# A change to a kernel

A Trainium2 kernel in raw Bass. Each change is traced through the code before it is run; then its result is given, and at the end why.

## The inputs

From the reference program:

~~~python
kernel_name = 'mk_conv_preact_d4_conv_nchw256_r2_c52a7f'
~~~

The reference program's inputs, by name, type and shape:

~~~text
x: float32 [16, 128, 32, 32]
L0_conv_w_off: float32 [3, 128, 3, 3]
L0_conv_b_off: float32 [3]
L0_conv_w_dw: float32 [128, 1, 3, 3]
L0_conv_w_pw: float32 [128, 128, 1, 1]
L1_conv_off_w: float32 [18, 128, 3, 3]
L1_conv_off_b: float32 [18]
L1_conv_mod_w: float32 [9, 128, 3, 3]
L1_conv_mod_b: float32 [9]
L1_conv_w: float32 [128, 128, 3, 3]
L1_conv_b: float32 [128]
L2_conv_weight: float32 [128, 128, 3, 3]
L2_conv_bias: float32 [128]
L2_conv_r_matrix: float32 [128, 128, 3, 3]
L3_conv_proj_in_w: float32 [128, 128]
L3_conv_proj_in_b: float32 [128]
L3_conv_hk_dw_w: float32 [64, 1, 1, 7]
L3_conv_hk_dw_b: float32 [64]
L3_conv_hk_pw_w: float32 [40, 64]
L3_conv_hk_pw_b: float32 [40]
L3_conv_vk_dw_w: float32 [64, 1, 7, 1]
L3_conv_vk_dw_b: float32 [64]
L3_conv_vk_pw_w: float32 [40, 64]
L3_conv_vk_pw_b: float32 [40]
L3_conv_cb_w1: float32 [32, 64]
L3_conv_cb_b1: float32 [32]
L3_conv_cb_w2: float32 [64, 32]
L3_conv_cb_b2: float32 [64]
L3_conv_proj_out_w: float32 [128, 128]
L3_conv_proj_out_b: float32 [128]
~~~

## The kernel

This version passes the check below. Parts that the changes do not touch are left out, as marked.

~~~python
from contextlib import ExitStack
import concourse.bass as bass
from concourse import mybir
F32 = mybir.dt.float32
I32 = mybir.dt.int32
ALU = mybir.AluOpType
ACT = mybir.ActivationFunctionType
AX = mybir.AxisListType
C = 128
H = W = 32
N = H * W
HALF = 512
PAD = 2
PW = W + 2 * PAD
TILES = 8
STRIPS = 4
SW = W // STRIPS
K9 = 9
GROUP = 4
EPS = 1e-5
BR, BC = 10, 12
BLK = BR * BC
C2 = 64
TAPS = 5
LPAD = 3
LW = W + 2 * LPAD
V_B1, V_B2, V_BIN1, V_BIN2, V_BCB1, V_BCB2, V_BOUT, V_DWHB, V_DWVB = range(9)
V_DWH, V_DWV = 9, 16
V_KHB, V_KVB = 23, 28
V_DW0 = 33
V_N = 42
T_IOTA = 0
T_GAVG = T_IOTA + 32
T_ONES = T_GAVG + C
T_BLK = T_ONES + C
T_LIN = T_BLK + C
T_POS = T_LIN + 2 * TILES
T_EY = T_POS + 2 * TILES * K9
T_EX = T_EY + BR
T_SEL = T_EX + K9 * BC
T_ORG = T_SEL + 32
TAB_N = T_ORG + 2 * TILES
NEAR0, NEAR = 2.0, 1.0
EARLY, LATE = 6, 9
DVE_STEPS = 109
START_STEPS = 30
class Signal:
    def __init__(self, sem, per_pass, start=1):
        self.sem, self.per_pass, self.start = sem, per_pass, start
    def at(self, i, n):
        assert self.start or n
        return i * self.per_pass + n + self.start
class Own:
    def __init__(self, eng, steps, i):
        self.eng, self.steps, self.i, self.n = eng, steps, i, 0
    def finished(self, n):
        self.eng.wait_ge(self.steps.sem, self.steps.at(self.i, n))
    def step(self, ins):
        ins.then_inc(self.steps.sem, 1)
        self.n += 1
    def settle(self):
        self.eng.wait_ge(self.steps.sem, self.steps.at(self.i, self.n))
def conv_preact_kernel(nc, x_d, ident_d, tab_d, vec_d, offb_d, w0off_d, w0dw_pw_d, w1off_d, w1_d, w2_d, r2_d,
                       win_d, win2T_d, cb1T_d, cb2T_d, kh_d, kv_d, woT_d, out_d):
    PASSES = x_d.shape[0] // 2
    with ExitStack() as ctx:
        def sb(name, shape, dt=F32):
            return ctx.enter_context(nc.sbuf_tensor(name, shape, dt))
        def sem(name):
            return ctx.enter_context(nc.semaphore(name))
        signals = []
        def signal(name, per_pass):
            signals.append(Signal(sem(name), per_pass))
            return signals[-1]
# ... lines 75 to 83 left out
        w2 = sb("w2", [C, K9, C])
# ... lines 85 to 93 left out
        xin = [sb(f"xin{s}", [C, N]) for s in range(2)]
        x = [sb(f"x{s}", [C, N]) for s in range(2)]
        yout = [sb(f"yout{s}", [C, N]) for s in range(2)]
        xn = [sb(f"xn{s}", [C, PW, PW]) for s in range(2)]
        img = [sb(f"img{s}", [C, PW, PW]) for s in range(2)]
        gst = [sb(f"gst{s}", [C, 24]) for s in range(2)]
        om = [sb(f"om{s}", [C, 3, TILES, K9]) for s in range(2)]
        om0 = [sb(f"om0{s}", [C, 3, TILES]) for s in range(2)]
        mk = [sb(f"mk{s}", [C, TILES * K9]) for s in range(2)]
        xT = [sb(f"xT{s}", [C, TILES, C]) for s in range(2)]
# ... lines 104 to 107 left out
        neg_half = sb("neg_half", [C, 1])
        GTs = sb("GTs", [C, 2, N])
        GT = [GTs[:, b, :] for b in range(2)]
# ... lines 111 to 125 left out
        xc = sb("xc", [C, N])
        xm = q_strips[1]
        at = sb("at", [C, N])
        wss = sb("wss", [C, C])
        wo2 = xT[0][:, 0:2, :]
        st3 = sb("st3", [C, 5])
        ps = [ctx.enter_context(nc.psum_tensor(f"ps{b}", [C, HALF], F32)) for b in range(2)]
        psO = [ctx.enter_context(nc.psum_tensor(f"psO{b}", [C, 2, HALF], F32)) for b in range(2)]
        psT = ctx.enter_context(nc.psum_tensor("psT", [C, 2, HALF], F32))
        iota32 = tab[:, T_IOTA:T_IOTA + 32]
        gavg = tab[:, T_GAVG:T_GAVG + C]
        ones = tab[:, T_ONES:T_ONES + C]
        blk64 = tab[:, T_BLK:T_BLK + C]
# ... lines 139 to 150 left out
        stats_ready = signal("stats_ready", 8)
        group_ready = signal("group_ready", 8)
        var_ready = signal("var_ready", 8)
        rstd_ready = signal("rstd_ready", 8)
        affine_ready = signal("affine_ready", 8)
        xn_ready = signal("xn_ready", 8)
# ... lines 157 to 176 left out
        G_OWN = 1 + K9 * 4
# ... lines 178 to 186 left out
        STEPS = TILES * 3
        POOL_AT = (6, 10, 14, 18)
        N_OWN = 7
# ... lines 190 to 197 left out
        def first_step(layer, s):
            return (2 * TILES + STEPS * s) if layer else TILES * s
        P_X2, P_U, P_XC = 1, 3, 5
        P_MEAN = 7
        P_KERN = 9
        P_GATE = P_KERN + 4 * TAPS
        P_OUT = P_GATE + 2
# ... lines 205 to 207 left out
        l3_wss = signal("l3_wss", 1)
# ... lines 209 to 212 left out
        start_own = signal("start_own", START_STEPS)
        def inner(t):
            return t[:, PAD:PAD + H, PAD:PAD + W]
        def bank(m):
            return psO[(m - 1) // 2 % 2][:, (m - 1) % 2, :]
        def tiled(t, b):
            return t[:, :, 16 * b:16 * b + 16].rearrange("p r (j c) -> p j r c", c=SW)
        def wait_apart(eng, *waits):
            for signal, value in waits:
                eng.wait_ge(signal.sem, value)
            eng.sem_inc(passed[eng], 1)
        block = ctx.enter_context(nc.Block())
        @block.sync
        def _(sp):
            for s in range(2):
                sp.dma_start(xin[s][:], x_d[s, :, :]).then_inc(x_landed[s].sem, 16)
            for dst, src in ((tab, tab_d), (vec, vec_d), (w0off, w0off_d), (offb, offb_d), (pwT, w0dw_pw_d),
                             (ident, ident_d)):
                sp.dma_start(dst[:], src).then_inc(early_landed, 16)
            sp.dma_start(w2[:], w2_d).then_inc(w2_landed, 16)
            sp.dma_start(samp[:, 0:2, :].rearrange("p a b -> p (a b)")[:, 0:K9 * C], r2_d).then_inc(w2_landed, 16)
            for dst, src in ((w1off, w1off_d), (win, win_d), (win2T, win2T_d), (cb1T, cb1T_d), (cb2T, cb2T_d), (w1, w1_d),
                             (kh_w, kh_d), (kv_w, kv_d), (woT, woT_d)):
                sp.dma_start(dst[:], src).then_inc(late_landed, 16)
            def store(i, s):
                sp.wait_ge(y_ready.sem, y_ready.at(i, s + 1))
                sp.dma_start(out_d[2 * i + s, :, :], yout[s][:]).then_inc(y_stored[s].sem, 16)
            if PASSES > 1:
                with sp.Fori(0, PASSES - 1) as i:
                    for s in range(2):
                        sp.wait_ge(added.sem, added.at(i, s + 1))
                        sp.dma_start(xin[s][:], x_d[2 * i + 2 + s, :, :]).then_inc(x_landed[s].sem, 16)
                    for s in range(2):
                        store(i, s)
                    for s in range(2):
                        sp.wait_ge(y_stored[s].sem, y_stored[s].at(i, 16))
                        sp.sem_inc(yout_free.sem, 1)
            for s in range(2):
                store(PASSES - 1, s)
            for s in range(2):
                sp.wait_ge(y_stored[s].sem, y_stored[s].at(PASSES - 1, 16))
        @block.gpsimd
        def _(pool):
            for each in signals:
                pool.sem_inc(each.sem, each.start)
            for t in (xn[0], xn[1], img[0], img[1], x2p, ahp, u3):
                nc.gpsimd.memset(t[:], 0.0).then_inc(borders_zero, 1)
            nc.gpsimd.memset(neg_half[:], -0.5).then_inc(borders_zero, 1)
            pool.wait_ge(borders_zero, 8)
            with pool.Fori(0, PASSES) as i:
                for n in range(8):
                    g = gst[n % 2]
                    pool.wait_ge(var_ready.sem, var_ready.at(i, n + 1))
                    nc.gpsimd.tensor_tensor(out=g[:, 18:19], in0=g[:, 17:18], in1=neg_half[:],
                                            op=ALU.pow).then_inc(rstd_ready.sem, 1)
        @block.tensor
        def _(pe):
            mm = nc.tensor.matmul
            pe.wait_ge(early_landed, EARLY * 16)
            def group_mean(i, n):
                pe.wait_ge(stats_ready.sem, stats_ready.at(i, n + 1))
                mm(ps[n % 2][:, 0:2], gavg, gst[n % 2][:, 12:14], start=True, stop=True).then_inc(group_ready.sem, 1)
            def offset_parts(n, src, w):
                dst = psO[n % 2] if n >= 2 else psT
                for h in range(2):
                    for k in range(K9):
                        g = k % 4
                        last = mm(dst[32 * g:32 * g + 32, h, :], w[:, k, :], window(src)(h, k),
                                  start=(k < 4), stop=(k >= K9 - 4), skip_group_check=True)
                last.then_inc(parts_product.sem, 1)
            def offsets(i, n, m):
                s = n % 2
                pe.wait_ge(parts_ready.sem, parts_ready.at(i, n + 1))
                for t in range(TILES):
                    last = mm(ps[s][:, 4 + m * t:4 + m * t + m], off_parts[s][:, C * t:C * t + C],
                              tab[:, T_SEL:T_SEL + m], start=True, stop=True)
                last.then_inc(offs_ready.sem, 1)
            def image_T(s, finished):
                for q in range(TILES):
                    last = nc.tensor.transpose(psT[:, q // 4, C * (q % 4):C * (q % 4) + C],
                                               q_strips[s][:, C * q:C * q + C], ident[:])
                last.then_inc(finished.sem, 1)
            def conv(dst, wgt, rhs, between={}):
                for h in range(2):
                    for k in range(K9):
                        if (h, k) in between:
                            between[h, k]()
                        last = mm(dst[:, h, :], wgt[:, k, :], rhs(h, k), start=(k == 0), stop=(k == K9 - 1))
                last.then_inc(conv_ready.sem, 1)
            def window(src):
                return lambda h, k: src[:, PAD + 16 * h + k // 3 - 1:PAD + 16 * h + k // 3 + 15,
                                        PAD + k % 3 - 1:PAD + k % 3 - 1 + W]
# ... lines 305 to 373 left out
            def far(i, n):
                pe.wait_ge(far_input.sem, far_input.at(i, n + 1))
                mm(ps[n % 2][:, 2:3], ones, flagf[n % 2][:, 0:1], start=True, stop=True).then_inc(far_count.sem, 1)
            def start_means(j):
                for s in range(2):
                    group_mean(j, s)
            def start_parts(j, s):
                pe.wait_ge(xn_ready.sem, xn_ready.at(j, s + 1))
                if s:
                    pe.wait_ge(parts_ready.sem, parts_ready.at(j, 1))
                offset_parts(s, xn[s], w0off)
            def start_offsets(j):
                for s in range(2):
                    offsets(j, s, 3)
            def start_far(j):
                for s in range(2):
                    far(j, s)
            def one_pass(i, more):
# ... lines 392 to 418 left out
                for s in range(2):
# ... lines 420 to 438 left out
                    def samples(h, k):
                        return samp[:, k, HALF * h:HALF * h + HALF]
# ... lines 441 to 444 left out
                    else:
                        pe.wait_ge(added.sem, added.at(i, 3))
                        conv(psO[0], w1, samples, {(0, 4): lambda: group_mean(i, 4)})
                pe.wait_ge(xn_ready.sem, xn_ready.at(i, 5))
                conv(psO[1], w2, window(xn[0]), {(0, 6): lambda: group_mean(i, 5)})
                pe.wait_ge(xn_ready.sem, xn_ready.at(i, 6))
                conv(psO[0], w2, window(xn[1]), {(0, 6): lambda: group_mean(i, 6)})
                group_mean(i, 7)
                pe.wait_ge(xn_ready.sem, xn_ready.at(i, 8))
                pe.wait_ge(added.sem, added.at(i, 6))
                def img_rows(s, h):
                    return xn[s][:, PAD + 16 * h:PAD + 16 * h + 16, PAD:PAD + W]
                def product(m):
                    if m > 4:
                        pe.wait_ge(l3_act.sem, l3_act.at(i, m - 4))
                    return bank(m)
# ... lines 461 to 465 left out
                for h in range(2):
# ... lines 467 to 469 left out
                    last.then_inc(l3_product.sem, 1)
                def half(m, h, lhsT, rhs):
                    mm(product(m), lhsT, rhs[:, HALF * h:HALF * h + HALF], start=True, stop=True)\
                        .then_inc(l3_product.sem, 1)
                if more:
                    start_means(i + 1)
                for h in range(2):
                    pe.wait_ge(l3_act.sem, l3_act.at(i, P_U + h))
                    half(P_XC + h, h, cb2T[:], u3)
# ... lines 479 to 490 left out
                if more:
                    start_far(i + 1)
                pe.wait_ge(l3_wss.sem, l3_wss.at(i, 1))
                for h in range(2):
                    half(P_GATE + h, h, wss[:], xc)
                pe.wait_ge(l3_maps.sem, l3_maps.at(i, 2))
                pe.wait_ge(l3_act.sem, l3_act.at(i, P_GATE + 1))
                for s in range(2):
                    for h in range(2):
                        hh = slice(HALF * h, HALF * h + HALF)
                        mm(psO[s][:, h, :], woT[:, s, 0, :], sm[:, hh], start=True, stop=False)
                        last = mm(psO[s][:, h, :], wo2[:, s, :], at[:, hh], start=False, stop=True)
                    last.then_inc(l3_product.sem, 1)
            start_means(0)
            start_parts(0, 0)
            start_parts(0, 1)
            start_offsets(0)
            start_far(0)
            pe.wait_ge(late_landed, LATE * 16)
            mm(psT[:, 0, 0:C2], win[:], cb1T[:], start=True, stop=True).then_inc(prep, 1)
            mm(psT[0:C2, 1, 0:1], cb1T[:], vec[0:C2, V_BIN1:V_BIN1 + 1], start=True, stop=True).then_inc(prep, 1)
            pe.wait_ge(weights_ready, 2)
            pe.wait_ge(borders_zero, 8)
# ... lines 514 to 518 left out
        def _(act):
            def copy(out, in_):
                return nc.scalar.activation(out, in_, ACT.Copy)
            def dense(i, base, GTt, Gdr, smp):
                for t in range(TILES):
                    act.wait_ge(GTt.sem, GTt.at(i, base + t + 1))
                    if t >= 2:
                        act.wait_ge(smp.sem, smp.at(i, base + t - 1))
                    else:
                        act.wait_ge(smp.sem, smp.at(i, base))
                    copy(Gd[t % 2][:].rearrange("p q c -> p (q c)"),
                         psT[:].rearrange("p b c -> p (b c)")).then_inc(Gdr.sem, 1)
            def wide_windows(whole):
                return bass.AP(whole.tensor, whole.offset, [whole.ap[0], [SW, STRIPS], [PW, PW], [1, BC]])
            def normalise(i, n):
                s = n % 2
                act.wait_ge(affine_ready.sem, affine_ready.at(i, n + 1))
                src = (xin if n < 2 else x)[s]
                nc.scalar.activation(inner(xn[s]), src[:].rearrange("p (r c) -> p r c", c=W), ACT.Identity,
                                     bias=gst[s][:, 20:21], scale=gst[s][:, 19:20]).then_inc(xn_ready.sem, 1)
            def parts(i, n):
                s = n % 2
                act.wait_ge(parts_product.sem, parts_product.at(i, n + 1))
                for b in range(2):
                    last = copy(off_parts[s].rearrange("p (j b r c) -> p j b r c", b=2, j=STRIPS, c=SW)[:, :, b],
                                (psO[s] if n >= 2 else psT)[:, b, :].rearrange("p (r j c) -> p j r c", j=STRIPS, c=SW))
                last.then_inc(parts_ready.sem, 1)
            def start_normalise(j):
                for s in range(2):
                    normalise(j, s)
            def start_parts(j, s):
                act.wait_ge(xn_ready.sem, xn_ready.at(j, s + 1))
                copy(strip12[s][:], wide_windows(xn[s][:])).then_inc(wide_ready.sem, 1)
                parts(j, s)
            def start_masks(j):
                for s in range(2):
                    act.wait_ge(om_ready.sem, om_ready.at(j, s + 1))
                    nc.scalar.activation(mk[s][:, 0:TILES], om0[s][:, 2, :], ACT.Sigmoid).then_inc(mask_ready.sem, 1)
            def one_pass(i, more):
# ... lines 558 to 628 left out
                        act.sem_inc(g_xT.sem, 1)
                        act.sem_inc(g_Gd.sem, K9 * TILES)
                        act.sem_inc(g_smp_sb.sem, K9)
                for n in range(4, 8):
                    normalise(i, n)
                for h in range(2):
                    act.wait_ge(l3_product.sem, l3_product.at(i, P_X2 + h))
                    nc.scalar.activation(x2p[:, 16 * h:16 * h + 16, LPAD:LPAD + W],
                                         bank(P_X2 + h).rearrange("p (r c) -> p r c", c=W),
                                         ACT.Identity, bias=vec[:, V_BIN2:V_BIN2 + 1]).then_inc(l3_act.sem, 1)
                for h in range(2):
                    act.wait_ge(l3_product.sem, l3_product.at(i, P_U + h))
                    nc.scalar.activation(u3[0:C2, HALF * h:HALF * h + HALF], bank(P_U + h)[0:C2], ACT.Relu,
                                         bias=bu[:]).then_inc(l3_act.sem, 1)
                for h in range(2):
                    act.wait_ge(l3_product.sem, l3_product.at(i, P_XC + h))
                    nc.scalar.activation(xc[:, HALF * h:HALF * h + HALF], bank(P_XC + h), ACT.Identity,
                                         bias=vec[:, V_BCB2:V_BCB2 + 1]).then_inc(l3_act.sem, 1)
                for h in range(2):
                    act.wait_ge(l3_product.sem, l3_product.at(i, P_MEAN + h))
                    copy(xm[:, HALF * h:HALF * h + HALF], bank(P_MEAN + h)).then_inc(l3_act.sem, 1)
                if more:
                    start_normalise(i + 1)
                for v in range(2):
                    for h in range(2):
                        for t in range(TAPS):
# ... lines 655 to 657 left out
                            nc.scalar.activation(kern[:, t, HALF * h:HALF * h + HALF], bank(m), ACT.Tanh,
                                                 bias=vec[:, b:b + 1]).then_inc(l3_act.sem, 1)
                        if more and v == 0:
                            start_parts(i + 1, h)
                if more:
                    start_masks(i + 1)
                for h in range(2):
                    act.wait_ge(l3_product.sem, l3_product.at(i, P_GATE + h))
                    nc.scalar.activation(sg[:, HALF * h:HALF * h + HALF], bank(P_GATE + h), ACT.Sigmoid)\
                        .then_inc(l3_act.sem, 1)
                act.wait_ge(l3_csum.sem, l3_csum.at(i, 1))
                nc.scalar.activation(st3[:, 2:3], st3[:, 1:2], ACT.Sigmoid, scale=1.0 / N).then_inc(l3_csig.sem, 1)
            act.wait_ge(borders_zero, 8)
            start_normalise(0)
            start_parts(0, 0)
            start_parts(0, 1)
            start_masks(0)
# ... lines 675 to 679 left out
        def _(dve):
            v_ = nc.vector
            dve.wait_ge(early_landed, EARLY * 16)
            def weights():
                for k in range(K9):
                    v_.tensor_scalar(w0[:, k, :], pwT[:], vec[:, V_DW0 + k:V_DW0 + k + 1], None, ALU.mult)
                dve.wait_ge(w2_landed, 32)
                n2 = K9 * C
                f2 = w2[:].rearrange("p k o -> p (k o)")
                flat = samp[:].rearrange("p a b -> p (a b)")
                r2, sgn, t2, neg = (flat[:, n * n2:(n + 1) * n2] for n in range(4))
                v_.tensor_scalar(sgn, f2, 0.0, None, ALU.is_gt)
                v_.tensor_scalar(neg, f2, 0.0, None, ALU.is_lt)
                v_.tensor_scalar(t2, r2, 0.5, 0.7, ALU.is_gt, ALU.mult).then_inc(prep_dve, 1)
                dve.wait_ge(prep_dve, 1)
                v_.tensor_tensor(sgn, sgn, neg, ALU.subtract)
                v_.tensor_scalar(r2, r2, 0.5, 0.175, ALU.is_lt, ALU.mult).then_inc(prep_dve, 1)
                dve.wait_ge(prep_dve, 2)
                v_.tensor_tensor(t2, t2, r2, ALU.add).then_inc(prep_dve, 1)
                dve.wait_ge(prep_dve, 3)
                v_.tensor_tensor(t2, t2, sgn, ALU.mult).then_inc(prep_dve, 1)
                dve.wait_ge(prep_dve, 4)
                v_.scalar_tensor_tensor(f2, f2, 0.5, t2, ALU.mult, ALU.add).then_inc(weights_ready, 1)
            def stats(own, n, src):
                g = gst[n % 2]
                for h in range(2):
                    own.step(v_.bn_stats(g[:, 6 * h:6 * h + 6], src[:, HALF * h:HALF * h + HALF]))
                wait_apart(dve, (own.steps, own.steps.at(own.i, own.n)))
                own.step(v_.bn_aggr(g[:, 12:14], g[:, 0:12]))
                own.settle()
                v_.scalar_tensor_tensor(g[:, 13:14], g[:, 12:13], g[:, 12:13], g[:, 13:14], ALU.mult, ALU.add)\
                    .then_inc(stats_ready.sem, 1)
            def affine(own, n):
                g = gst[n % 2]
                dve.wait_ge(group_ready.sem, group_ready.at(own.i, n + 1))
                own.step(v_.tensor_copy(g[:, 14:16], ps[n % 2][:, 0:2]))
                own.settle()
                own.step(v_.scalar_tensor_tensor(g[:, 16:17], g[:, 14:15], g[:, 14:15], g[:, 15:16],
                                                 ALU.mult, ALU.subtract))
                own.settle()
                v_.tensor_scalar(g[:, 17:18], g[:, 16:17], -1.0, EPS, ALU.mult, ALU.add)\
                    .then_inc(var_ready.sem, 1)
                dve.wait_ge(rstd_ready.sem, rstd_ready.at(own.i, n + 1))
                own.step(v_.tensor_scalar(g[:, 19:20], g[:, 18:19], 1.0 / 9 if n // 2 == 1 else 1.0, None, ALU.mult))
                own.settle()
                v_.tensor_scalar(g[:, 20:21], g[:, 14:15], g[:, 19:20], -1.0, ALU.mult, ALU.mult)\
                    .then_inc(affine_ready.sem, 1)
            def hats_dense(s, settle, step, uv, mask, gain):
                h = hat[s]
                step(v_.tensor_tensor(h[:], iota32.unsqueeze(1).broadcast_to((C, 2 * TILES, 32)),
                                      uv.broadcast_to((C, 2 * TILES, 32)), ALU.subtract))
                settle()
                step(v_.scalar_tensor_tensor(h[:], h[:], -1.0, h[:], ALU.mult, ALU.max))
                settle()
                step(v_.tensor_scalar(h[:], h[:], 1.0, 0.0, ALU.subtract, ALU.min))
                settle()
                step(v_.scalar_tensor_tensor(h[:, TILES:], h[:, TILES:], gain, mask.broadcast_to((C, TILES, 32)),
                                             ALU.mult, ALU.mult))
                settle()
            def dense(i_, base, s, GTr, GTt):
                for t in range(TILES):
                    dve.wait_ge(GTt.sem, GTt.at(i_, base + (t - 1 if t >= 2 else 0)))
                    v_.tensor_tensor(GT[t % 2].rearrange("p (j a b) -> p j a b", j=STRIPS, b=SW),
                                     hat[s][:, t, :].unsqueeze(1).unsqueeze(3).broadcast_to((C, STRIPS, H, SW)),
                                     hat[s][:, TILES + t, :].rearrange("p (j b) -> p j b", b=SW).unsqueeze(2)
                                     .broadcast_to((C, STRIPS, H, SW)), ALU.mult).then_inc(GTr.sem, 1)
            def far_flag(own, s, offsets, reach):
                own.step(v_.tensor_reduce(out=flagf[s][:, 1:2], in_=offsets,
                                          op=ALU.max, axis=AX.X, apply_absolute_value=True))
                own.settle()
                v_.tensor_scalar(flagf[s][:, 0:1], flagf[s][:, 1:2], reach, None, ALU.is_gt)\
                    .then_inc(far_input.sem, 1)
            def load_flag(i, n):
                dve.wait_ge(far_count.sem, far_count.at(i, n + 1))
                v_.tensor_copy(flag[n % 2][:], ps[n % 2][:, 2:3]).then_inc(far_ready.sem, 1)
            def block_copy(i, o, b):
                dve.wait_ge(n_blkp.sem, n_blkp.at(i, o + 1))
                if o >= 2:
                    dve.wait_ge(n_smp.sem, n_smp.at(i, o - 1))
                v_.tensor_copy(xblk[b][:].rearrange("p h c -> p (h c)"), psT[0:BLK, 1, 0:2 * C])\
                    .then_inc(n_blk.sem, 1)
            def tile_order(s, src):
                return v_.tensor_copy(q_strips[s][:].rearrange("p (j r c) -> p j r c", j=STRIPS, c=SW),
                                      inner(src).rearrange("p r (j c) -> p j r c", c=SW))
            def start_stats(own):
                for s in range(2):
                    dve.wait_ge(x_landed[s].sem, x_landed[s].at(own.i, 16))
                    stats(own, s, xin[s])
            def start_affine(own):
                for s in range(2):
                    affine(own, s)
            def start_offsets(own):
                for s in range(2):
                    dve.wait_ge(offs_ready.sem, offs_ready.at(own.i, s + 1))
                    v_.tensor_tensor(om0[s][:].rearrange("p g t -> p t g"),
                                     ps[s][:, 4:4 + 3 * TILES].rearrange("p (t g) -> p t g", g=3),
                                     offb[:, 27:30].unsqueeze(1).broadcast_to((C, TILES, 3)), ALU.add)\
                        .then_inc(om_ready.sem, 1)
                    dve.wait_ge(om_ready.sem, om_ready.at(own.i, s + 1))
                    far_flag(own, s, om0[s][:, 0:2, :].rearrange("p g t -> p (g t)"), NEAR0)
# ... lines 780 to 792 left out
            def one_pass(i, more):
                own = Own(dve, dve_own, i)
                nxt = Own(dve, start_own, i + 1)
                def pool3(s, part):
                    if part == 0:
                        dve.wait_ge(xn_ready.sem, xn_ready.at(i, 3 + s))
                    else:
                        own.settle()
# ... lines 801 to 810 left out
                for s in range(2):
                    wait_apart(dve, (far_ready, far_ready.at(i, s + 1)))
                    far = dve.value_load(flag[s][0:1, 0:1])
                    with dve.If(far > 0):
                        dve.wait_ge(xn_ready.sem, xn_ready.at(i, s + 1))
                        tile_order(s, xn[s]).then_inc(strips_ready.sem, 1)
                        dense(i, TILES * s, s, GT_ready, GTt_ready)
# ... lines 818 to 846 left out
                for s in range(2):
# ... lines 848 to 861 left out
                        def gstep(ins):
                            ins.then_inc(g_own.sem, 1)
                            count[0] += 1
                        def gsettle():
                            v = g_own.at(i, G_OWN * s + count[0])
                            dve.wait_ge(g_own.sem, v if tap[0] is None else v + tap[0] * 4)
# ... lines 868 to 887 left out
                    with dve.Else():
                        cnt = [0]
                        def nstep(ins):
                            ins.then_inc(n_own.sem, 1)
                            cnt[0] += 1
                        def nsettle():
                            dve.wait_ge(n_own.sem, n_own.at(i, N_OWN * s + cnt[0]))
                        TK = TILES * K9
# ... lines 896 to 917 left out
                        for n in range(STEPS + 1):
                            if n < STEPS:
# ... lines 920 to 924 left out
                                v_.tensor_tensor(GT1[n % 2][:].rearrange("p k (a b) -> p k a b", b=BC),
                                                 hy[:, t, three, :].unsqueeze(3).broadcast_to((C, 3, BR, BC)),
                                                 hx[:, t, three, :].unsqueeze(2).broadcast_to((C, 3, BR, BC)),
                                                 ALU.mult).then_inc(n_GT.sem, 1)
                            if n:
                                block_copy(i, first_step(1, s) + n - 1, (n - 1) % 2)
# ... lines 931 to 940 left out
                    dve.wait_ge(added.sem, added.at(i, 3 + s))
                    stats(own, 4 + s, x[s])
                    affine(own, 4 + s)
                for s in range(2):
                    dve.wait_ge(conv_ready.sem, conv_ready.at(i, 5 + s))
                    v_.scalar_tensor_tensor(x[s][:], psO[1 - s][:].rearrange("p b c -> p (b c)"),
                                            vec[:, V_B2:V_B2 + 1], x[s][:], ALU.add, ALU.add).then_inc(added.sem, 1)
                    dve.wait_ge(added.sem, added.at(i, 5 + s))
                    stats(own, 6 + s, x[s])
                    affine(own, 6 + s)
                if more:
                    start_stats(nxt)
                def rows3(t, h):
                    return t[:, HALF * h:HALF * h + HALF].rearrange("p (r c) -> p r c", c=W)
                for v in range(2):
# ... lines 956 to 958 left out
                    def shifted(t, d, h, v=v):
                        return t[:, 16 * h:16 * h + 16, d:d + W] if v == 0 else t[:, 16 * h + d:16 * h + d + 16, :]
                    done = [own.n, own.n]
                    for h, d in [(h, n - 3 * h) for n in range(10) for h in range(2) if 0 <= n - 3 * h < 7]:
# ... lines 963 to 976 left out
                            done[h] = own.n
                        else:
                            ins.then_inc(l3_dw.sem, 1)
                        if more and (v, h, d) == (0, 0, 6):
                            start_affine(nxt)
                    if more and v == 1:
                        start_offsets(nxt)
                    for h in range(2):
# ... lines 985 to 999 left out
                        def term(t):
                            if t in (0, 4):
                                own.finished(pair_done)
                            dve.wait_ge(l3_act.sem, l3_act.at(i, P_KERN + TAPS * (2 * v + h) + t))
                            own.step(v_.scalar_tensor_tensor(terms[t], taps[t], 0.5 if t in (0, 4) else 1.0,
                                                             rows3(kern[:, t, :], h), ALU.mult, ALU.mult))
                            done[t] = own.n
                        def add(t):
                            own.finished(max(done["sum"] if t > 1 else done[0], done[t]))
                            if t == 4 and v == 1:
                                own.step(v_.scalar_tensor_tensor(out, out, 1.0, terms[t], ALU.mult, ALU.add,
                                                                 accum_out=st3[:, 3 * h:3 * h + 1]))
                            else:
                                own.step(v_.tensor_tensor(out, out, terms[t], ALU.add))
                            done["sum"] = own.n
# ... lines 1015 to 1018 left out
                        own.settle()
                own.step(v_.tensor_tensor(st3[:, 4:5], st3[:, 0:1], st3[:, 3:4], ALU.add))
                own.settle()
                v_.tensor_scalar(wss[:], blk64, st3[:, 4:5], 1.0 / N, ALU.mult, ALU.mult).then_inc(l3_wss.sem, 1)
                dve.wait_ge(l3_act.sem, l3_act.at(i, P_MEAN + 1))
                v_.scalar_tensor_tensor(tmp3, at[:], 1.0, xm[:], ALU.mult, ALU.mult, accum_out=st3[:, 1:2])\
                    .then_inc(l3_csum.sem, 1)
                if more:
                    start_hats(nxt, 0)
                dve.wait_ge(l3_act.sem, l3_act.at(i, P_GATE + 1))
                v_.tensor_tensor(sm, sg, xc[:], ALU.mult).then_inc(l3_maps.sem, 1)
                dve.wait_ge(l3_csig.sem, l3_csig.at(i, 1))
                v_.tensor_scalar(wo2, woT[:, :, 1, :], st3[:, 2:3], None, ALU.mult).then_inc(l3_maps.sem, 1)
                if more:
                    start_hats(nxt, 1)
# ... lines 1034 to 1038 left out
                        .then_inc(y_ready.sem, 1)
                assert own.n == DVE_STEPS and nxt.n == (START_STEPS if more else 0), (own.n, nxt.n)
            first = Own(dve, start_own, 0)
            start_stats(first)
            start_affine(first)
            weights()
            start_offsets(first)
            for s in range(2):
# ... lines 1047 to 1061 left out
    row, col = p // SW, p % SW
# ... lines 1063 to 1084 left out
    both = lambda v: np.concatenate([v, v])
    taps = lambda w: np.ascontiguousarray(w.transpose(1, 2, 3, 0).reshape(w.shape[1], K9, w.shape[0]))
    def diagonal(w):
        z = np.zeros((2, w.shape[0], 2, w.shape[1]), np.float32)
        z[0, :, 0] = w
        z[1, :, 1] = w
        return z.reshape(2 * w.shape[0], 2 * w.shape[1])
    def output_weights(w):
        z = np.zeros((2, C2, 2, 2, C), np.float32)
        for s in range(2):
            for m in range(2):
                z[s, :, s, m] = w[C2 * m:C2 * m + C2]
        return z.reshape(C, 2, 2, C)
    def strip(w, b):
        heads = np.arange(C2) // (C2 // 8)
        ws = np.stack([diagonal(w[heads * TAPS + t].T) for t in range(TAPS)], 1)
        return np.ascontiguousarray(ws), np.stack([both(b[heads * TAPS + t]) for t in range(TAPS)], 1)
# ... lines 1102 to 1135 left out
        "w2": taps(a["L2_conv_weight"]),
# ... lines 1137 to 1145 left out
def kernel(**inputs):
    import numpy as np
    import concourse.bacc as bacc
    from concourse.bass_utils import run_bass_kernel_spmd
    arrays = {k: np.ascontiguousarray(v) for k, v in layout({k: np.asarray(v) for k, v in inputs.items()}).items()}
    nc = bacc.Bacc("TRN2", target_bir_lowering=False, num_devices=1)
    args = [nc.dram_tensor(f"in_{k}", v.shape, mybir.dt.from_np(v.dtype), kind="ExternalInput").ap()
            for k, v in arrays.items()]
    out = nc.dram_tensor("out", arrays["x"].shape, F32, kind="ExternalOutput").ap()
    conv_preact_kernel(nc, *args, out)
    r = run_bass_kernel_spmd(nc, [{f"in_{k}": v for k, v in arrays.items()}], core_ids=[0])
    return r.results[0]["out"].reshape(inputs["x"].shape)
~~~

## The check

Each version is built for the chip and then run in the instruction-level simulator with its race detector on. The run must end, and the outputs must be finite and agree with the reference within bounds. A version can fail by a data race, a semaphore race, a deadlock, NaN or inf, wrong values, a read of memory that it has not written, or a refusal by the build. The simulator fills memory that was never written with NaN and refuses most reads of bytes that still belong to an earlier tile. The race detector takes semaphore waits and drains, with what follows from them, as order. Queue order serves between TensorE's matmuls and transposes, except in the row-tile case below; on another engine it does not order a compute instruction's write after an earlier compute instruction's read, whatever the distance. It also counts as data races, when nothing orders them, two engines on one PSUM bank and 32-partition quadrant, reads included; two matmuls from different row tiles of one tiling mode into one bank and quadrant; and two Pool instructions in which different Q7 cores both read or both write the same 16 partitions, the cores being counted from each operand's start partition. A wait on an engine's compute instruction covers its earlier compute instructions. Most reads of SBUF or PSUM bytes last written under another tensor's name are refused, padding included.

## Change 1, to the kernel above

~~~diff
--- before.py
+++ after.py
@@ -96,7 +96,8 @@
         yout = [sb(f"yout{s}", [C, N]) for s in range(2)]
         xn = [sb(f"xn{s}", [C, PW, PW]) for s in range(2)]
         img = [sb(f"img{s}", [C, PW, PW]) for s in range(2)]
-        gst = [sb(f"gst{s}", [C, 24]) for s in range(2)]
+        gst = [sb(f"gst{s}", [C, 21]) for s in range(2)]
+        gst0 = [sb(f"gst0{s}", [C, 21]) for s in range(2)]
         om = [sb(f"om{s}", [C, 3, TILES, K9]) for s in range(2)]
         om0 = [sb(f"om0{s}", [C, 3, TILES]) for s in range(2)]
         mk = [sb(f"mk{s}", [C, TILES * K9]) for s in range(2)]
@@ -126,7 +127,7 @@
         xc = sb("xc", [C, N])
         xm = q_strips[1]
         at = sb("at", [C, N])
-        wss = sb("wss", [C, C])
+        wss = xT[0][:, 2, :]
         wo2 = xT[0][:, 0:2, :]
         st3 = sb("st3", [C, 5])
         ps = [ctx.enter_context(nc.psum_tensor(f"ps{b}", [C, HALF], F32)) for b in range(2)]
@@ -213,6 +214,12 @@
         start_own = signal("start_own", START_STEPS)
         def inner(t):
             return t[:, PAD:PAD + H, PAD:PAD + W]
+        def norm(n):
+            return (gst0[n % 2], HALF - 2) if n < 2 else (gst[n % 2], 0)
+        def block0_norm(s, first):
+            return s if first else s - 2
+        def block3_norm(s, more):
+            return (8 if more else 6) + s
         def bank(m):
             return psO[(m - 1) // 2 % 2][:, (m - 1) % 2, :]
         def tiled(t, b):
@@ -259,24 +266,38 @@
                 nc.gpsimd.memset(t[:], 0.0).then_inc(borders_zero, 1)
             nc.gpsimd.memset(neg_half[:], -0.5).then_inc(borders_zero, 1)
             pool.wait_ge(borders_zero, 8)
-            with pool.Fori(0, PASSES) as i:
-                for n in range(8):
-                    g = gst[n % 2]
-                    pool.wait_ge(var_ready.sem, var_ready.at(i, n + 1))
-                    nc.gpsimd.tensor_tensor(out=g[:, 18:19], in0=g[:, 17:18], in1=neg_half[:],
-                                            op=ALU.pow).then_inc(rstd_ready.sem, 1)
+            def rsqrt(i, n):
+                g, _ = norm(n)
+                pool.wait_ge(var_ready.sem, var_ready.at(i, n + 1))
+                nc.gpsimd.tensor_tensor(out=g[:, 18:19], in0=g[:, 17:18], in1=neg_half[:],
+                                        op=ALU.pow).then_inc(rstd_ready.sem, 1)
+            def one_pass(i, more):
+                for n in range(2, 6):
+                    rsqrt(i, n)
+                if more:
+                    for s in range(2):
+                        rsqrt(i + 1, block0_norm(s, False))
+                for s in range(2):
+                    rsqrt(i, block3_norm(s, more))
+            for s in range(2):
+                rsqrt(0, block0_norm(s, True))
+            if PASSES > 1:
+                with pool.Fori(0, PASSES - 1) as i:
+                    one_pass(i, True)
+            one_pass(PASSES - 1, False)
         @block.tensor
         def _(pe):
             mm = nc.tensor.matmul
             pe.wait_ge(early_landed, EARLY * 16)
             def group_mean(i, n):
                 pe.wait_ge(stats_ready.sem, stats_ready.at(i, n + 1))
-                mm(ps[n % 2][:, 0:2], gavg, gst[n % 2][:, 12:14], start=True, stop=True).then_inc(group_ready.sem, 1)
+                g, col = norm(n)
+                mm(ps[n % 2][:, col:col + 2], gavg, g[:, 12:14], start=True, stop=True).then_inc(group_ready.sem, 1)
             def offset_parts(n, src, w):
                 dst = psO[n % 2] if n >= 2 else psT
                 for h in range(2):
                     for k in range(K9):
-                        g = k % 4
+                        g = (K9 * h + k) % 4
                         last = mm(dst[32 * g:32 * g + 32, h, :], w[:, k, :], window(src)(h, k),
                                   start=(k < 4), stop=(k >= K9 - 4), skip_group_check=True)
                 last.then_inc(parts_product.sem, 1)
@@ -374,9 +395,9 @@
             def far(i, n):
                 pe.wait_ge(far_input.sem, far_input.at(i, n + 1))
                 mm(ps[n % 2][:, 2:3], ones, flagf[n % 2][:, 0:1], start=True, stop=True).then_inc(far_count.sem, 1)
-            def start_means(j):
-                for s in range(2):
-                    group_mean(j, s)
+            def start_means(j, first):
+                for s in range(2):
+                    group_mean(j, block0_norm(s, first))
             def start_parts(j, s):
                 pe.wait_ge(xn_ready.sem, xn_ready.at(j, s + 1))
                 if s:
@@ -446,10 +467,11 @@
                         pe.wait_ge(added.sem, added.at(i, 3))
                         conv(psO[0], w1, samples, {(0, 4): lambda: group_mean(i, 4)})
                 pe.wait_ge(xn_ready.sem, xn_ready.at(i, 5))
-                conv(psO[1], w2, window(xn[0]), {(0, 6): lambda: group_mean(i, 5)})
+                conv(psO[1], w2, window(xn[0]), {(0, 6): lambda: group_mean(i, 5),
+                                                 **({(1, 4): lambda: start_means(i + 1, False)} if more else {})})
                 pe.wait_ge(xn_ready.sem, xn_ready.at(i, 6))
-                conv(psO[0], w2, window(xn[1]), {(0, 6): lambda: group_mean(i, 6)})
-                group_mean(i, 7)
+                conv(psO[0], w2, window(xn[1]), {(0, 6): lambda: group_mean(i, block3_norm(0, more))})
+                group_mean(i, block3_norm(1, more))
                 pe.wait_ge(xn_ready.sem, xn_ready.at(i, 8))
                 pe.wait_ge(added.sem, added.at(i, 6))
                 def img_rows(s, h):
@@ -471,8 +493,6 @@
                 def half(m, h, lhsT, rhs):
                     mm(product(m), lhsT, rhs[:, HALF * h:HALF * h + HALF], start=True, stop=True)\
                         .then_inc(l3_product.sem, 1)
-                if more:
-                    start_means(i + 1)
                 for h in range(2):
                     pe.wait_ge(l3_act.sem, l3_act.at(i, P_U + h))
                     half(P_XC + h, h, cb2T[:], u3)
@@ -492,7 +512,7 @@
                     start_far(i + 1)
                 pe.wait_ge(l3_wss.sem, l3_wss.at(i, 1))
                 for h in range(2):
-                    half(P_GATE + h, h, wss[:], xc)
+                    half(P_GATE + h, h, wss, xc)
                 pe.wait_ge(l3_maps.sem, l3_maps.at(i, 2))
                 pe.wait_ge(l3_act.sem, l3_act.at(i, P_GATE + 1))
                 for s in range(2):
@@ -501,7 +521,7 @@
                         mm(psO[s][:, h, :], woT[:, s, 0, :], sm[:, hh], start=True, stop=False)
                         last = mm(psO[s][:, h, :], wo2[:, s, :], at[:, hh], start=False, stop=True)
                     last.then_inc(l3_product.sem, 1)
-            start_means(0)
+            start_means(0, True)
             start_parts(0, 0)
             start_parts(0, 1)
             start_offsets(0)
@@ -532,10 +552,11 @@
                 return bass.AP(whole.tensor, whole.offset, [whole.ap[0], [SW, STRIPS], [PW, PW], [1, BC]])
             def normalise(i, n):
                 s = n % 2
+                g, _ = norm(n)
                 act.wait_ge(affine_ready.sem, affine_ready.at(i, n + 1))
                 src = (xin if n < 2 else x)[s]
                 nc.scalar.activation(inner(xn[s]), src[:].rearrange("p (r c) -> p r c", c=W), ACT.Identity,
-                                     bias=gst[s][:, 20:21], scale=gst[s][:, 19:20]).then_inc(xn_ready.sem, 1)
+                                     bias=g[:, 20:21], scale=g[:, 19:20]).then_inc(xn_ready.sem, 1)
             def parts(i, n):
                 s = n % 2
                 act.wait_ge(parts_product.sem, parts_product.at(i, n + 1))
@@ -543,9 +564,9 @@
                     last = copy(off_parts[s].rearrange("p (j b r c) -> p j b r c", b=2, j=STRIPS, c=SW)[:, :, b],
                                 (psO[s] if n >= 2 else psT)[:, b, :].rearrange("p (r j c) -> p j r c", j=STRIPS, c=SW))
                 last.then_inc(parts_ready.sem, 1)
-            def start_normalise(j):
-                for s in range(2):
-                    normalise(j, s)
+            def start_normalise(j, first):
+                for s in range(2):
+                    normalise(j, block0_norm(s, first))
             def start_parts(j, s):
                 act.wait_ge(xn_ready.sem, xn_ready.at(j, s + 1))
                 copy(strip12[s][:], wide_windows(xn[s][:])).then_inc(wide_ready.sem, 1)
@@ -629,7 +650,7 @@
                         act.sem_inc(g_xT.sem, 1)
                         act.sem_inc(g_Gd.sem, K9 * TILES)
                         act.sem_inc(g_smp_sb.sem, K9)
-                for n in range(4, 8):
+                for n in (4, 5, block3_norm(0, more), block3_norm(1, more)):
                     normalise(i, n)
                 for h in range(2):
                     act.wait_ge(l3_product.sem, l3_product.at(i, P_X2 + h))
@@ -648,7 +669,7 @@
                     act.wait_ge(l3_product.sem, l3_product.at(i, P_MEAN + h))
                     copy(xm[:, HALF * h:HALF * h + HALF], bank(P_MEAN + h)).then_inc(l3_act.sem, 1)
                 if more:
-                    start_normalise(i + 1)
+                    start_normalise(i + 1, False)
                 for v in range(2):
                     for h in range(2):
                         for t in range(TAPS):
@@ -668,7 +689,7 @@
                 act.wait_ge(l3_csum.sem, l3_csum.at(i, 1))
                 nc.scalar.activation(st3[:, 2:3], st3[:, 1:2], ACT.Sigmoid, scale=1.0 / N).then_inc(l3_csig.sem, 1)
             act.wait_ge(borders_zero, 8)
-            start_normalise(0)
+            start_normalise(0, True)
             start_parts(0, 0)
             start_parts(0, 1)
             start_masks(0)
@@ -701,7 +722,7 @@
                 dve.wait_ge(prep_dve, 4)
                 v_.scalar_tensor_tensor(f2, f2, 0.5, t2, ALU.mult, ALU.add).then_inc(weights_ready, 1)
             def stats(own, n, src):
-                g = gst[n % 2]
+                g, _ = norm(n)
                 for h in range(2):
                     own.step(v_.bn_stats(g[:, 6 * h:6 * h + 6], src[:, HALF * h:HALF * h + HALF]))
                 wait_apart(dve, (own.steps, own.steps.at(own.i, own.n)))
@@ -710,9 +731,9 @@
                 v_.scalar_tensor_tensor(g[:, 13:14], g[:, 12:13], g[:, 12:13], g[:, 13:14], ALU.mult, ALU.add)\
                     .then_inc(stats_ready.sem, 1)
             def affine(own, n):
-                g = gst[n % 2]
+                g, col = norm(n)
                 dve.wait_ge(group_ready.sem, group_ready.at(own.i, n + 1))
-                own.step(v_.tensor_copy(g[:, 14:16], ps[n % 2][:, 0:2]))
+                own.step(v_.tensor_copy(g[:, 14:16], ps[n % 2][:, col:col + 2]))
                 own.settle()
                 own.step(v_.scalar_tensor_tensor(g[:, 16:17], g[:, 14:15], g[:, 14:15], g[:, 15:16],
                                                  ALU.mult, ALU.subtract))
@@ -761,13 +782,13 @@
             def tile_order(s, src):
                 return v_.tensor_copy(q_strips[s][:].rearrange("p (j r c) -> p j r c", j=STRIPS, c=SW),
                                       inner(src).rearrange("p r (j c) -> p j r c", c=SW))
-            def start_stats(own):
+            def start_stats(own, first):
                 for s in range(2):
                     dve.wait_ge(x_landed[s].sem, x_landed[s].at(own.i, 16))
-                    stats(own, s, xin[s])
-            def start_affine(own):
-                for s in range(2):
-                    affine(own, s)
+                    stats(own, block0_norm(s, first), xin[s])
+            def start_affine(own, first):
+                for s in range(2):
+                    affine(own, block0_norm(s, first))
             def start_offsets(own):
                 for s in range(2):
                     dve.wait_ge(offs_ready.sem, offs_ready.at(own.i, s + 1))
@@ -941,15 +962,17 @@
                     dve.wait_ge(added.sem, added.at(i, 3 + s))
                     stats(own, 4 + s, x[s])
                     affine(own, 4 + s)
+                if more:
+                    start_stats(nxt, False)
                 for s in range(2):
                     dve.wait_ge(conv_ready.sem, conv_ready.at(i, 5 + s))
                     v_.scalar_tensor_tensor(x[s][:], psO[1 - s][:].rearrange("p b c -> p (b c)"),
                                             vec[:, V_B2:V_B2 + 1], x[s][:], ALU.add, ALU.add).then_inc(added.sem, 1)
                     dve.wait_ge(added.sem, added.at(i, 5 + s))
-                    stats(own, 6 + s, x[s])
-                    affine(own, 6 + s)
-                if more:
-                    start_stats(nxt)
+                    stats(own, block3_norm(s, more), x[s])
+                    if more and s == 0:
+                        start_affine(nxt, False)
+                    affine(own, block3_norm(s, more))
                 def rows3(t, h):
                     return t[:, HALF * h:HALF * h + HALF].rearrange("p (r c) -> p r c", c=W)
                 for v in range(2):
@@ -977,8 +1000,6 @@
                             done[h] = own.n
                         else:
                             ins.then_inc(l3_dw.sem, 1)
-                        if more and (v, h, d) == (0, 0, 6):
-                            start_affine(nxt)
                     if more and v == 1:
                         start_offsets(nxt)
                     for h in range(2):
@@ -1019,7 +1040,7 @@
                         own.settle()
                 own.step(v_.tensor_tensor(st3[:, 4:5], st3[:, 0:1], st3[:, 3:4], ALU.add))
                 own.settle()
-                v_.tensor_scalar(wss[:], blk64, st3[:, 4:5], 1.0 / N, ALU.mult, ALU.mult).then_inc(l3_wss.sem, 1)
+                v_.tensor_scalar(wss, blk64, st3[:, 4:5], 1.0 / N, ALU.mult, ALU.mult).then_inc(l3_wss.sem, 1)
                 dve.wait_ge(l3_act.sem, l3_act.at(i, P_MEAN + 1))
                 v_.scalar_tensor_tensor(tmp3, at[:], 1.0, xm[:], ALU.mult, ALU.mult, accum_out=st3[:, 1:2])\
                     .then_inc(l3_csum.sem, 1)
@@ -1039,8 +1060,8 @@
                         .then_inc(y_ready.sem, 1)
                 assert own.n == DVE_STEPS and nxt.n == (START_STEPS if more else 0), (own.n, nxt.n)
             first = Own(dve, start_own, 0)
-            start_stats(first)
-            start_affine(first)
+            start_stats(first, True)
+            start_affine(first, True)
             weights()
             start_offsets(first)
             for s in range(2):
~~~

### Trace

1. The hunks, in order.
- `gst` shrinks from 24 to 21 columns, and `gst0[s]` of 21 columns is added.
- `wss` becomes `xT[0][:, 2, :]`.
- New index helpers: `norm`, `block0_norm`, `block3_norm`.
- Pool: the eight-fold loop becomes prologue, `one_pass(i, True)` and a last pass, on `var_ready` and `rstd_ready`.
- PE `group_mean`: columns 510:512 of `ps[s]` for n < 2, otherwise 0:2.
- `offset_parts`: `g = (K9 * h + k) % 4`, over psT/psO quadrants.
- PE: `start_means(i + 1, False)` moves into the `psO[1]` conv at (1, 4). Block 3 means are renumbered, and the old later call goes.
- `half(P_GATE + h, h, wss, xc)` uses the alias.
- ACT: `normalise` takes `g` from `norm`, with block 3 renumbered.
- DVE: `stats` and `affine` use `norm`. `start_stats(nxt, False)` moves before the block 3 loop, and `start_affine(nxt, False)` moves between `stats` and `affine` of block 3, s = 0. The old calls go.

2. Do the renumbered counts match the increments? `at(i, n)` is 8i + n + 1. The prologue uses n = 0, 1, with values 2 and 3. Pass 0 uses n = 2..5, values 4..7. Next block 0 is n = -2, -1 of pass 1: `at(1, -1)` = 8 and `at(1, 0)` = 9. Block 3 with more is n = 8, 9: `at(0, 9)` = 10 and `at(0, 10)` = 11. Pass 1 then starts with n = 2 at 12. In the last pass block 3 is n = 6, 7, giving 8i + 8 and 8i + 9, which follow n = 5 directly. The counts match.

3. Do all engines increment in that order? DVE stats: 4, 5, block 0 twice, block 3 twice. PE means: 4, 5, then `start_means` at (1, 4), then 8, then 9. Pool: 2..5, block 0, block 3. DVE affine: 4, 5, -2, -1, 8, 9. All agree. ACT differs, as block 3 is normalised before next block 0. `xn_ready` then reaches 8i + 9 after block 3, which is what PE's `xn_ready.at(i, 8)` wants. `at(j, s + 1)` is reached by block 0 afterwards. ACT's wait on `affine_ready` for block 0 has a lower value that is already met. This closes.

4. Are the selections by n right? -2 % 2 = 0 and -1 % 2 = 1. Both are < 2, so they select `gst0`, `xin` and column 510. n = 8, 9 select `gst` and `x`. The gain test `n // 2 == 1` holds only for 2 and 3. The highest column touched is 20, inside 21. Columns 510:512 end exactly at the 2 KiB bank's end.

5. Does the rotated `g` break an accumulation group? For h = 1, k = 0..3 gives g = 1, 2, 3, 0, each with `start=True` once. k = 5..8 gives 2, 3, 0, 1, each with `stop=True` once. Each half has its own bank. Summation over the quadrants is by `T_SEL`; its table is in left-out lines, but h = 0 already splits nine taps unevenly, and quadrant 1 is as valid a holder of the extra tap as quadrant 0. The writes are column tiles, not row tiles.

6. Does `wss` collide with `xT[0]`'s data? DVE writes it after the adds which wait on `conv_ready.at(i, 5 + s)`; PE's block 2 sampling products precede those convs in PE order. PE reads it in the gate products, after `l3_wss`. `wo2` occupies slices 0:2 and is disjoint from slice 2. PE reads `wo2` after the gate reads, so a next-pass writer ordered behind `wo2`'s reads is behind `wss`'s too; the `xT` writers are partly left out. Nothing printed breaks it.

7. Can the moved start work deadlock? The PE conv at (1, 4) needs `stats_ready` up to 8i + 9. DVE reaches it after `affine(5)`, which needs the mean issued at (0, 6), earlier in the same conv. It also needs `x_landed` of the next pass, whose loads wait only on `added.at(i, s + 1)`. DVE then waits `conv_ready.at(i, 5)`, after PE has passed. No cycle. `own` and `nxt` keep separate semaphores, and their counts only move, so the assertion holds.

8. Is `gst0` safe across engines? ACT reads columns 19:21 when normalising. The next DVE write there is one pass later, behind waits on `xn_ready` in later blocks. `xin` is reloaded only after `added` of the next pass. This closes.

9. The riskiest places are the shared banks `ps[0]` and `ps[1]`. First, PE's block 0 means: `ps[0]` is written after `stats_ready` 8i + 8. DVE's `affine(4)` and `affine(5)` copies precede that increment, so their reads are covered. `ps[1]` is covered likewise.

10. Next, the block 3 mean for s = 0. The DVE order, for i = 0:
- `stats(own, block3_norm(s, more), x[s])` increments `stats_ready` to 10.
- `start_affine(nxt, False)`: `group_ready.at(1, -1)` = 8, then `tensor_copy(g[:, 14:16], ps[n % 2][:, col:col + 2])` reads `ps[0][:, 510:512]`.
- The same for `ps[1]` at 9.
- `affine(own, 8)` waits `group_ready` 10 and reads `ps[0][:, 0:2]`.

PE, in `conv(psO[0], ...)` at (0, 6): `group_mean(0, 8)` waits `stats_ready.at(0, 9)` = 10 and writes `ps[0][:, 0:2]`.

11. Does anything put the copy of `ps[0][:, 510:512]` before that write? The copy stands after the increment to 10, so the wait on 10 does not cover it. PE's other preceding wait is `xn_ready.at(0, 6)`, from ACT's normalise of n = 5, and depends on `affine(5)`, which is earlier still. Between (0, 0) and (0, 6) of that conv there is no other wait. In the reverse direction, the copy waits only for `group_ready` 8, long before 10. So neither order is established.

12. Do disjoint columns save it? The Trainium skill's page "PSUM — Partial Sum Buffer" says that a TensorE write and a VectorE read in one bank × 32-partition quadrant collide even at disjoint columns, and that protection must go by bank × quadrant rather than address. `ps[0]` is [128, 512] fp32, one bank; both accesses cover all four quadrants. The two are even released by the same event: with the block 0 mean already done, DVE copies right after its statistic, and PE is released by it. The move to columns 510:512 keeps the data apart, not the bank.

13. Remaining places. The block 3 mean for s = 1 waits `stats_ready` 11, incremented after both start copies, so `ps[1]` is ordered. Later `offsets` and `far` writes follow waits on later events. In the last pass `more` is false and the conflict is absent; the prologue has `start_affine` right after `start_stats`, with no competing mean. The conflict needs `PASSES > 1`, which the Fori branches suggest; `layout` is left out.

14. Weighing: numbering and column selection close on printed lines, and nothing printed breaks the rotation or the alias. One fault remains, on every pass with `more`: PE's `ps[0]` write for block 3 against DVE's `ps[0]` read for next block 0. Values would remain right, as the columns differ, so no other failure is met first. The forecast is a data race by PSUM bank conflict.

Verdict before the run: it fails with a data race (chance of passing: 6 in 100).

### Result

The version failed with a data race.

~~~text
PsumBankConflict: PSUM bank conflict (core 0): PE WRITE(ps0) and the earlier DVE READ(ps0) both use PSUM bank 0, partitions 0-31, and nothing orders them: the earlier instruction is DVE instruction #273 and engine PE is only synchronized with DVE instructions through #272.
Prior Instruction I-7531 : DVE TensorCopy wait:S[group_ready]>=R[DVE_tmp_7528] out=[dt.float32@gst00_set+14:[[21, 128], [1, 2]]] in=[dt.float32@ps0_set+510:[[512, 128], [1, 2]]]  update:S[start_own]++1
Current Instruction I-2505 :  PE Matmult wait:S[stats_ready]>=R[PE_tmp_2502] out=[dt.float32@ps0_set:[[512, 128], [1, 2]]] in=[dt.float32@gst0_set+12:[[21, 128], [1, 2]], dt.float32@tab_set+32:[[742, 128], [1, 128]]] start_tensor_calc=True stop_tensor_calc=True tile_size=(128, 128) tile_position=(0, 0)  update:S[group_ready]++1
~~~

## Trying a fix

Step 11 found this fault. DVE #273 is the `start_own` copy of `ps0` columns 510:512; PE's `group_mean`, waiting on `stats_ready`, covers DVE through #272. Running `start_affine(nxt, False)` before that `stats` puts both copies under the existing wait.

~~~diff
--- before.py
+++ after.py
@@ -970,7 +970,7 @@
                                             vec[:, V_B2:V_B2 + 1], x[s][:], ALU.add, ALU.add).then_inc(added.sem, 1)
                     dve.wait_ge(added.sem, added.at(i, 5 + s))
-                    stats(own, block3_norm(s, more), x[s])
                     if more and s == 0:
                         start_affine(nxt, False)
+                    stats(own, block3_norm(s, more), x[s])
                     affine(own, block3_norm(s, more))
                 def rows3(t, h):
~~~

The wait on `stats_ready` 10 now follows both start copies, so `ps[0]` and `ps[1]` are free before the block 3 means. DVE's new wait on `group_ready` 8 and 9 is served by means issued inside the convolution that `conv_ready` has already reported, so no cycle appears. Pool order and step totals stay the same. A fault in left-out lines, around `xT[0]` or the next pass, remains the main risk. Chance of passing: 88 in 100.

The patched version passed the check.

The run confirms that the check no longer finds the conflict and that nothing else fails in the simulator; the patched version was not run on a chip. The patch cures the fault. It gives up the overlap of the start affine work with PE's block 3 mean for s = 0. The forecast's "DVE's new wait" is false: both waits were there already and only moved forward. The rotation and the `wss` alias were not tested alone.

## Why change 1 failed

The deciding rule comes from the message and the PSUM page of the Trainium skill: protection goes by bank and 32-partition quadrant. In the first kernel `stats` and `affine` of block 3 were adjacent, and `start_affine(nxt)` came later, before the next writers of `ps`.

A chip could be harmed whenever the two accesses meet in time: the page reports `PSUM_COLLISION`, status 1004 and mostly wrong data for a colliding reader.

The trace in hindsight. Steps 10 to 12 decided it. Step 7 is false in "whose loads wait only on `added.at(i, s + 1)`": from the second trip of SP's loop the loads also stand behind the previous trip's `y_ready` and `y_stored` waits. Those belong to an earlier pass, so no cycle follows. Step 14 is false for a chip in "Values would remain right, as the columns differ": by the PSUM page a colliding read mostly returns wrong data on a chip. The result settles step 13's doubt that `PASSES > 1`. Step 6 misnames the "block 2 sampling products": in the printed lines the samples feed the `w1` convolution, before block 2's normalisation, and block 2 is the `w2` convolution; the order that the step draws is not affected. Steps 5 and 6 leaned on left-out tables and `xT` writers; the patched version keeps the rotation and the `wss` alias and passes.

To carry over. When work of a second chain is slipped between a DVE step that releases PE and the PSUM read that used to follow it, check that every DVE access to the bank and quadrants that PE writes next is ordered against that write, for instance before the increment that releases PE or behind a wait for the write to finish; disjoint columns of one bank and quadrant give no protection.
